# A change to a kernel

A Trainium2 kernel in raw Bass. Each change is traced through the code before it is run; then its result is given, and at the end why.

## The inputs

From the reference program:

~~~python
kernel_name = 'mk_conv_attn_hybrid_d2_conv_nhwc384_r4_0fae6f'
~~~

The reference program's inputs, by name, type and shape:

~~~text
x: float32 [8, 32, 32, 96]
L0_conv_qkv_w: float32 [96, 288]
L0_conv_qkv_b: float32 [288]
L0_conv_proj_w: float32 [96, 96]
L0_conv_proj_b: float32 [96]
L0_conv_rel_pos_h: float32 [63, 16]
L0_conv_rel_pos_w: float32 [63, 16]
L1_attn_w_attn: float32 [96, 288]
L1_attn_w_proj: float32 [96, 96]
L1_ffn_gate_w: float32 [96, 4]
L1_ffn_gate_b: float32 [4]
L1_ffn_w1: float32 [4, 96, 384]
L1_ffn_b1: float32 [4, 384]
L1_ffn_w2: float32 [4, 384, 96]
L1_ffn_b2: float32 [4, 96]
~~~

## The kernel

This version passes the check below. Parts that the changes do not touch are left out, as marked.

~~~python
from contextlib import ExitStack
import concourse.bass as bass
from concourse import mybir
F32 = mybir.dt.float32
F32R = mybir.dt.float32r
BF16 = mybir.dt.bfloat16
ALU = mybir.AluOpType
ACT = mybir.ActivationFunctionType
AX = mybir.AxisListType.X
B, HS, WS, C = 8, 32, 32, 96
T = HS * WS
NH, HD = 6, 16
P = 128
NT = T // P
HALF = 512
NC = T // HALF
PAIRS = NH // 2
NE, HID = 4, 384
HJ = HID // P
GROUP = C // 32
SCALE = HD ** -0.5
BIG = 1.0e30
WIN = 2 * HS - 1
GN_EPS, LN_EPS, GATE_EPS = 1e-5, 1e-5, 1e-9
REL_STEP = 4
REL_FILLS = HS // (2 * REL_STEP)
ATT_FILLS = NH * NT
Q_SLOTS = (0, 0, 1, 1, 0, 2)
K_SLOTS = (0, 1, 0, 1, 2, 0)
C_ID, C_GRP, C_TIE, C_S1, C_S2, C_END = 0, 128, 224, 240, 241, 242
STAGES = ("p_gn", "p_qkv0", "gn", "attn1", "p_rel", "lead", "turn", "attn0", "qkv0", "attn0b", "norm", "mix")
LEAD = 8
QKV_AT = 2 * NT + 2
def max_cols(layer, t, kc):
    return max(0, min(HALF, (t + 1) * P - kc * HALF)) if layer else HALF
def max_steps(layer, heads):
    return [(h, t, kc) for h in heads for t in range(NT) for kc in range(NC) if max_cols(layer, t, kc)]
MAX_STEPS = {"attn0": max_steps(0, range(2, NH)), "attn1": max_steps(1, range(2, NH)), "lead": max_steps(0, range(2))}
PER_PAIR = [len(MAX_STEPS[s]) // (PAIRS - 1) for s in ("attn0", "attn1")]
LEAD_EARLY = 8
MAXES = [("max", i) for i in range(2 * NT)]
MIX = ([("up", 0), ("up", 1), ("rel", 0), ("down", 0), ("val0", 0), ("up", 2), ("down", 1), ("val0", 1), ("ln", 0), ("den", 0),
        ("rel", 1), ("up", 3), ("down", 2), ("up", 4), ("res", 0), ("down", 3), ("nrm", 0), ("rel", 2), ("up", 5), ("down", 4),
        ("up", 6), ("tr", 0), ("down", 5), ("rel", 3), ("up", 7), ("qk", 0), ("qk", 1), ("val", 0), ("lev", 0), ("val", 1),
        ("down", 6), ("up", 8), ("gate", 0), ("down", 7), ("back", 0), ("up", 9), ("down", 8), ("back", 1)]
       + MAXES[:2] + [("up", 10)] + MAXES[2:4] + [("down", 9)] + MAXES[4:6] + [("up", 11), ("back", 2)] + MAXES[6:8]
       + [("down", 10)] + MAXES[8:10] + [("down", 11)] + MAXES[10:12] + [("back", 3)] + MAXES[12:])
def there(stage, kind):
    if stage in ("p_gn", "p_qkv0", "p_rel"):
        return kind == "first"
    if stage in ("gn", "qkv0", "rel"):
        return kind in ("first", "second", "body")
    if stage in ("attn1", "turn", "norm", "a"):
        return kind != "first"
    return kind != "last"
def parts(kind):
    return [p for p in ("rel", "a", "next_mix") if there(p, kind)]
def part_of(what):
    return "a" if what[0] in ("up", "down", "back", "gate") else "rel" if what[0] in ("rel", "val0") else "next_mix"
def steps(stage, kind):
    return [x for x in MIX if part_of(x) in parts(kind)]
def fills(stage, kind):
    return [x for x in steps(stage, kind) if x[0] in ("up", "max", "res", "tr", "qk", "val", "val0")]
def by_act(what):
    return what[0] in ("up", "tr", "val", "val0")
_ATT = {"attn0": 1, "attn1": 1}
_PROJ = {"norm": 1, "next_mix": 1}
_DEN = {"turn": 1, "next_mix": 1}
_GN = {"p_gn": 1, "gn": 1}
_QKV0 = {"p_qkv0": 1, "qkv0": 1}
_LEVELS = {"p_qkv0": 2, "qkv0": 2, "next_mix": 2}
_NORMS = {**_GN, **_PROJ}
INCS = {
    "xt_in": {"gn": 16}, "x0_in": {"attn0": 16}, "out_done": {"a": 16},
    "gstat": _GN, "xnt_gn": _GN,
    "var_ready": _NORMS, "ln_var": _NORMS, "rs0": _NORMS,
    "t_full": {"p_qkv0": 4, "attn1": ATT_FILLS, "attn0": QKV_AT, "qkv0": 2,
               "attn0b": ATT_FILLS - QKV_AT, "rel": 2, "a": NE * HJ, "next_mix": 6 + 2 * NT},
    "s_full": {**{s: len(m) for s, m in MAX_STEPS.items()}, "norm": 4, "a": 2 * NE},
    "m_full": {"attn1": PAIRS, "lead": 1, "attn0": PAIRS - 1, "a": 1},
    "gsum_full": _GN, "gsum_free": _GN,
    "y_full": {"a": NE},
    "o_free": {s: PAIRS for s in _ATT},
    "lvl1": _LEVELS, "lvl2": _LEVELS, "lvl3": {"p_qkv0": 2, "qkv0": 2, "next_mix": 1},
    "lvl3_k1": {"next_mix": 1}, "wide3": {"p_qkv0": 2, "qkv0": 2},
    "spill_q": {"p_qkv0": 32, "qkv0": 32, "next_mix": 16}, "spill_k": {"p_qkv0": 32, "qkv0": 32, "next_mix": 16},
    "qr_in": {"p_qkv0": 96, "qkv0": 96}, "ab_in": {"p_qkv0": 384, "qkv0": 384},
    "l1_in": {"next_mix": 192}, "l1_first": {"next_mix": 192},
    "rel_full": {"p_rel": REL_FILLS, "rel": REL_FILLS}, "rel_free": {"p_rel": REL_FILLS, "rel": REL_FILLS},
    "rel_lead": {"p_rel": 4 * REL_FILLS, "rel": 4 * REL_FILLS},
    "rowmax": {"attn1": PAIRS - 1, "lead": 1, "attn0": PAIRS - 1},
    "negmax_in": {"attn1": 16 * PAIRS, "lead": 16, "attn0": 16 * (PAIRS - 1)},
    "p_used": {s: ATT_FILLS for s in _ATT},
    "h_used": {"a": NE * (HJ - 1)},
    "au_in": {s: 128 * PAIRS for s in _ATT},
    "lnl": _DEN, "il0": _DEN, "att_ready": _DEN, "xn_tok_ready": _PROJ,
    "gate_max_ready": {"a": 1}, "gate_exp_ready": {"a": 1},
    "pool_chain": {"turn": 4},
    "dve_chain": {"p_gn": 8, "gn": 8, "norm": 8, "a": 12, "next_mix": 10},
}
for _r in "tsmy":
    INCS[f"{_r}_free"] = dict(INCS[f"{_r}_full"])
INCS["ta_free"] = {"p_qkv0": 2, "rel": 2, "a": NE * HJ, "next_mix": 3}
INCS["r_free"] = {"qkv0": 2}
INCS["t_free"] |= {"p_qkv0": 2, "qkv0": 0, "rel": 0, "a": 0, "next_mix": 3 + 2 * NT}
START = 2
def kind_of(it):
    if it is None:
        return "first"
    return "body" if not isinstance(it, int) else {0: "second", B - 2: "pre"}.get(it, "last")
def incs(sem, stage, kind):
    table = INCS[sem]
    if stage == "mix":
        return sum(table.get(p, 0) for p in parts(kind))
    return table.get(stage, 0) if there(stage, kind) else 0
def before(sem, stage, kind):
    return sum(incs(sem, s, kind) for s in STAGES[:STAGES.index(stage)])
def total(sem, kind):
    return before(sem, "mix", kind) + incs(sem, "mix", kind)
PER = {s: total(s, "body") for s in INCS}
def upto(sem, it, stage, n):
    kind = kind_of(it)
    here = START + before(sem, stage, kind) + n
    if it is None:
        return here
    here += total(sem, "first")
    if kind == "second":
        return here
    if kind == "last":
        return here + total(sem, "second") + (B - 3) * PER[sem] + total(sem, "pre")
    return it * PER[sem] + (total(sem, "second") - PER[sem] + here)
def att_t(layer, n):
    return ("attn0b", n - QKV_AT) if layer == 0 and n >= QKV_AT else (f"attn{layer}", n)
def att_m(layer, p):
    return ("attn1", p) if layer else ("attn0", p - 1) if p else ("lead", 0)
def next_layer0(it):
    return kind_of(it) in ("first", "second", "body")
def next_lead(it):
    return kind_of(it) != "last"
def t_slot(stage, n):
    return n % 2
def s_bank(stage, n):
    return n % 2
def q_from(layer, kt):
    return kt * P if layer else 0
def build(nc, x_tok, x_t, consts, hots, masks, w_qkv0, b_qkv0, w_p0, b_p0, rel_h, rel_w, w_qkv1, w_p1, gate_w, gate_b,
          w1, b1, w2, b2, out):
    with ExitStack() as ctx:
        def sb(name, shape, dt=F32):
            return ctx.enter_context(nc.sbuf_tensor(name, shape, dt))
        def ps(name, shape):
            return ctx.enter_context(nc.psum_tensor(name, shape, F32))
        sems = {n: ctx.enter_context(nc.semaphore(n)) for n in INCS}
        xt_in = sems["xt_in"]
        x0_in = sems["x0_in"]
        out_done = sems["out_done"]
        gstat = sems["gstat"]
        xnt_gn = sems["xnt_gn"]
        var_ready = sems["var_ready"]
        ln_var = sems["ln_var"]
        rs0 = sems["rs0"]
        t_full = sems["t_full"]
        s_full = sems["s_full"]
        m_full = sems["m_full"]
        y_full = sems["y_full"]
        o_free = sems["o_free"]
        lvl1 = sems["lvl1"]
        lvl2 = sems["lvl2"]
        lvl3 = sems["lvl3"]
        pool_chain = sems["pool_chain"]
        lvl3_k1 = sems["lvl3_k1"]
        wide3 = sems["wide3"]
        spill_q = sems["spill_q"]
        spill_k = sems["spill_k"]
        qr_in = sems["qr_in"]
        ab_in = sems["ab_in"]
        l1_in = sems["l1_in"]
        l1_first = sems["l1_first"]
        rel_lead, rel_full, rel_free = sems["rel_lead"], sems["rel_full"], sems["rel_free"]
        rowmax = sems["rowmax"]
        gsum_full, gsum_free = sems["gsum_full"], sems["gsum_free"]
        negmax_in = sems["negmax_in"]
        p_used = sems["p_used"]
        ta_free = sems["ta_free"]
        h_used = sems["h_used"]
        au_in = sems["au_in"]
        lnl = sems["lnl"]
        il0 = sems["il0"]
        att_ready = sems["att_ready"]
        xn_tok_ready = sems["xn_tok_ready"]
        gate_max_ready = sems["gate_max_ready"]
        gate_exp_ready = sems["gate_exp_ready"]
        dve_chain = sems["dve_chain"]
        t_free, r_free = sems["t_free"], sems["r_free"]
        s_free = sems["s_free"]
        m_free = sems["m_free"]
        y_free = sems["y_free"]
        const_in = ctx.enter_context(nc.semaphore("const_in"))
        setup = ctx.enter_context(nc.semaphore("setup"))
        first_x = ctx.enter_context(nc.semaphore("first_x"))
        cst = sb("cst", [P, C_END])
        ident = cst[:, C_ID:C_ID + P]
# ... lines 203 to 222 left out
        xf = sb("xf", [C + 1, T])
# ... lines 224 to 260 left out
        scr = nc.dram_tensor("scr", [C, 2, 3, T], BF16).ap()
        scr32 = nc.dram_tensor("scr32", [C, 4, T], F32).ap()
        scr_d = scr.rearrange("(h d) s l t -> d s l h t", d=HD)
        scr1 = nc.dram_tensor("scr1", [C, 2, 3, T], BF16).ap()
# ... lines 265 to 283 left out
            def fill_slots(dst, src_d, s, slots, heads, done):
                for n, l in enumerate(slots):
                    sp.dma_start(dst[n * HD:(n + 1) * HD, heads, :], src_d[:, s, l, heads]).then_inc(done, 16)
            def gather(it, layer, p):
                sp.wait_ge(o_free, upto("o_free", it, f"attn{layer}", p + 1))
                for hh in range(2):
                    for c in range(NC):
                        h, j = 2 * p + hh, 32 * (2 * hh + c)
                        rows, cols = slice(h * HD, (h + 1) * HD), slice(c * HALF, (c + 1) * HALF)
                        sp.dma_start(au[rows, cols], ot[j:j + HD, p, :]).then_inc(au_in, 16)
                        sp.dma_start(lb[rows, cols], ot[j + HD:j + 2 * HD, p, :]).then_inc(au_in, 16)
            def spill_levels(it, st):
                sp.wait_ge(lvl3, upto("lvl3", it, st, 1))
                sp.dma_start(scr[:, 0], split[:, 0]).then_inc(spill_q, 16)
                sp.wait_ge(lvl3, upto("lvl3", it, st, 2))
                sp.dma_start(scr[:, 1], split[:, 1]).then_inc(spill_k, 16)
                sp.wait_ge(spill_q, upto("spill_q", it, st, 16))
                fill_slots(qr, scr_d, 0, Q_SLOTS, slice(0, NH), qr_in)
            def spill_wide(it, st):
                sp.wait_ge(wide3, upto("wide3", it, st, 1))
                sp.dma_start(scr32[:, 0:2], qb_raw[0:C, 0:2, :]).then_inc(spill_q, 16)
                sp.wait_ge(wide3, upto("wide3", it, st, 2))
                sp.dma_start(scr32[:, 2:4], qb_raw[0:C, 2:4, :]).then_inc(spill_k, 16)
                sp.wait_ge(spill_q, upto("spill_q", it, st, 32))
                sp.wait_ge(spill_k, upto("spill_k", it, st, 32))
            def operands0(heads):
                fill_slots(qa, scr_d, 0, Q_SLOTS[:4], heads, ab_in)
                fill_slots(ka, scr_d, 1, K_SLOTS[:4], heads, ab_in)
                for n in range(2):
                    rows = slice(64 + n * HD, 64 + (n + 1) * HD)
                    sp.dma_start(qb_raw[rows, heads, :], scr32_d[:, n, heads]).then_inc(ab_in, 16)
                    sp.dma_start(kb_raw[rows, heads, :], scr32_d[:, 3 - n, heads]).then_inc(ab_in, 16)
            def slots1(it):
                sp.wait_ge(lvl3, upto("lvl3", it, "mix", 1))
                sp.dma_start(scr1[:, 0], split[:, 0]).then_inc(spill_q, 16)
                sp.wait_ge(lvl3_k1, upto("lvl3_k1", it, "mix", 1))
                sp.dma_start(scr1[:, 1], split[:, 1]).then_inc(spill_k, 16)
                sp.wait_ge(spill_q, upto("spill_q", it, "mix", 16))
                fill_slots(qr, scr1_d, 0, Q_SLOTS, slice(0, 2), l1_first)
                sp.wait_ge(spill_k, upto("spill_k", it, "mix", 16))
                fill_slots(kr, scr1_d, 1, K_SLOTS, slice(0, 2), l1_first)
                fill_slots(qr, scr1_d, 0, Q_SLOTS, slice(2, NH), l1_in)
                fill_slots(kr, scr1_d, 1, K_SLOTS, slice(2, NH), l1_in)
            def load_x(row):
                sp.dma_start(xg[0:C, :], x_t[row]).then_inc(xt_in, 16)
            def attention1(it):
                if next_layer0(it):
                    load_x(it + 2)
                for p in range(PAIRS):
                    gather(it, 1, p)
# ... lines 334 to 347 left out
            def store(it, row):
                sp.wait_ge(y_free, upto("y_free", it, "mix", NE))
                sp.dma_start(out[row], x2[:, :, :]).then_inc(out_done, 16)
# ... lines 351 to 374 left out
        def _(pe):
            mm = nc.tensor.matmul
            def take_t(it, stage, n):
                pe.wait_ge(t_free, upto("t_free", it, stage, n - 1))
                return psT[:, t_slot(stage, n), :]
            def take_mixed(it, stage, what):
                all_fills = fills(stage, kind_of(it))
                n = all_fills.index(what)
                until = all_fills[:n - 1] if n >= 2 else []
                act = len([x for x in until if by_act(x)])
                if until and by_act(until[-1]):
                    pe.wait_ge(ta_free, upto("ta_free", it, stage, act))
                else:
                    pe.wait_ge(t_free, upto("t_free", it, stage, len(until) - act))
                return psT[:, t_slot(stage, n), :]
            def qk(layer, o, s):
                k, w, x = C + 1 - layer, wqkv[layer], (xg, xnt)[layer]
                for c in range(NC):
                    last = mm(o[0:C, c * HALF:(c + 1) * HALF], w[0:k, s * C:(s + 1) * C],
                              x[0:k, c * HALF:(c + 1) * HALF], start=True, stop=True)
                last.then_inc(t_full, 1)
            def val(layer, o, half):
                k, w, x = C + 1 - layer, wqkv[layer], (xg, xnt)[layer]
                for i in range(4):
                    t = 4 * half + i
                    last = mm(o[:, i * C:(i + 1) * C], x[0:k, t * P:(t + 1) * P], w[0:k, 2 * C:3 * C],
                              start=True, stop=True)
                last.then_inc(t_full, 1)
            def bias(it, stage, g):
                pe.wait_ge(rel_free, upto("rel_free", it, stage, g))
                o = psOM[:, :, :].rearrange("p b f -> p (b f)")
                q_cols = qr[0:C, :, :].rearrange("c h (a b) -> c h a b", b=WS)
                for i in range(REL_STEP):
                    for u in range(2):
                        r = REL_STEP * (2 * g + u) + i
                        window = slice(HS - 1 - r, 2 * HS - 1 - r)
                        j = 2 * HS * u
                        mm(o[j:j + HS, 256 * i:256 * i + NH * WS], relt[:, 0, window], qr[0:C, :, r * WS:(r + 1) * WS],
                           start=True, stop=True)
                        last = mm(o[j + HS:j + 2 * HS, 256 * i:256 * i + NH * HS], relt[:, 1, window],
                                  q_cols[:, :, :, r], start=True, stop=True)
                last.then_inc(rel_full, 1)
            def max_scores(it, st, fill):
                h, t, kc = MAX_STEPS[st][fill]
                layer = 1 if st == "attn1" else 0
                n = max_cols(layer, t, kc)
                pe.wait_ge(s_free, upto("s_free", it, st, fill - 1))
                bank = psS[:, s_bank(st, fill), :]
                q, k, rows = ((qa, ka, P), (qr, kr, C))[layer]
                diagonal = layer == 1 and (t + 1) * P <= (kc + 1) * HALF
                last = mm(bank[:, 0:n], q[0:rows, h, t * P:(t + 1) * P], k[0:rows, h, kc * HALF:kc * HALF + n],
                          start=True, stop=not diagonal)
                if diagonal:
                    last = mm(bank[:, n - P:n], ident_b[:, :], mask_q[:, :], start=False, stop=True)
                last.then_inc(s_full, 1)
            def transpose_max(it, layer, p):
                ms, n = att_m(layer, p)
                if layer == 1 and p == 0:
                    pe.wait_ge(t_free, upto("t_free", it, ms, 0))
                else:
                    pe.wait_ge(rowmax, upto("rowmax", it, ms, p if layer else n + 1))
                pe.wait_ge(m_free, upto("m_free", it, ms, n))
                mm(psM[0:2 * NT, 0:P], mrow[:, p % 2, :], ident, is_transpose=True, start=True,
                   stop=True).then_inc(m_full, 1)
            def attention(it, layer):
                st, v = f"attn{layer}", vs[layer]
                def scores(p, kt, hh, between):
                    h, q0, ks = 2 * p + hh, q_from(layer, kt), slice(kt * P, (kt + 1) * P)
                    ts, n = att_t(layer, (p * NT + kt) * 2 + hh)
                    if ts == "attn0b" and n < 2 and next_layer0(it):
                        pe.wait_ge(r_free, upto("r_free", it, "qkv0", n + 1))
                        o = psT[:, t_slot(ts, n), :]
                    else:
                        o = take_t(it, ts, n)
                    for c in range(NC):
                        a, b = max(q0, c * HALF), (c + 1) * HALF
                        if a < b:
                            if layer == 0:
                                mm(o[:, a:b], ka[:, h, ks], qa[:, h, a:b], start=True, stop=False)
                                last = mm(o[:, a:b], kb[:, h, ks], qb[:, h, a:b], start=False, stop=True)
                            else:
                                last = mm(o[:, a:b], kr[:, h, ks], qr[:, h, a:b], start=True, stop=a != q0)
                                if a == q0:
                                    last = mm(o[:, a:a + P], ident_b[:, :], mask_k[:, :], start=False, stop=True)
                        if c == NC - 1:
                            last.then_inc(t_full, 1)
                        between()
                def values(p, kt):
                    q0 = q_from(layer, kt)
                    if kt == 0:
                        pe.wait_ge(o_free, upto("o_free", it, st, p))
                    for hh in range(2):
                        ts, n = att_t(layer, (p * NT + kt) * 2 + hh)
                        pe.wait_ge(t_free, upto("t_free", it, ts, n + 1))
                        for c in range(NC):
                            a, j = max(q0, c * HALF), 32 * (2 * hh + c)
                            if a >= (c + 1) * HALF:
                                continue
                            end = NT if layer == 0 else (c + 1) * HALF // P
                            last = mm(psO[j:j + 2 * HD, a - c * HALF:HALF], v[:, kt, 2 * p + hh, :],
                                      probs[:, (2 * kt + hh) % 4, a:(c + 1) * HALF], start=kt == 0, stop=kt == end - 1)
                        last.then_inc(p_used, 1)
                n = PER_PAIR[layer]
                lead = layer == 1 and next_lead(it)
                if layer == 1:
                    pe.wait_ge(y_free, upto("y_free", it, st, 0))
                    transpose_max(it, 1, 0)
                    pe.wait_ge(l1_in, upto("l1_in", it, "attn1", 0))
                    for fill in range(LEAD):
                        max_scores(it, st, fill)
                for p in range(PAIRS):
                    next_q = layer == 0 and p == 1 and next_layer0(it)
                    skip = LEAD if layer == 1 and p == 0 else 0
                    ahead = [(st, f) for f in range(p * n + skip, (p + 1) * n)] if p + 1 < PAIRS else []
                    if lead and p:
                        early = range(LEAD_EARLY) if p == 1 else range(LEAD_EARLY, len(MAX_STEPS["lead"]))
                        ahead += [("lead", f) for f in early]
                    points, sent = [0], [0]
                    def between():
                        points[0] += 1
                        until = min(len(ahead), len(ahead) * points[0] // (5 * (NT - 2)))
                        for stage, fill in ahead[sent[0]:until]:
                            if stage == "lead" and fill == 0:
                                pe.wait_ge(ab_in, upto("ab_in", it, "lead", 0))
                            max_scores(it, stage, fill)
                        sent[0] = until
                    if layer == 0:
                        pe.wait_ge(negmax_in, upto("negmax_in", it, st, 16 * p))
                    else:
                        pe.wait_ge(negmax_in, upto("negmax_in", it, st, 16 * (p + 1)))
                    for kt in range(NT):
                        for hh in range(2):
                            scores(p, kt, hh, between)
                        if kt >= 1:
                            values(p, kt - 1)
                        between()
                        if kt == 0 and next_q:
                            next_qkv(it, "qkv0")
                        if kt == 0 and layer == 1 and p == 1 and next_layer0(it):
                            group_means(it, "gn")
                        if kt == NT - 2 and p + 1 < PAIRS:
                            transpose_max(it, layer, p + 1)
                        elif kt == NT - 2 and lead:
                            transpose_max(it, 0, 0)
                        if layer == 0 and p == PAIRS - 1 and it is not None:
                            if kt == 1:
                                res_norm(it)
                            elif kt == NT - 2:
                                tr_norm(it)
                    values(p, NT - 1)
            def res_norm(it):
                pe.wait_ge(att_ready, upto("att_ready", it, "turn", 1))
                for b in range(NC):
                    pe.wait_ge(s_free, upto("s_free", it, "norm", b - 1))
                    for i in range(4):
                        t = 4 * b + i
                        last = mm(psS[:, b, i * C:(i + 1) * C], att[0:C, t * P:(t + 1) * P], wp[1][:, :], start=True,
                                  stop=True)
                    last.then_inc(s_full, 1)
            def tr_norm(it):
                pe.wait_ge(xn_tok_ready, upto("xn_tok_ready", it, "norm", 1))
                for b in range(NC):
                    pe.wait_ge(s_free, upto("s_free", it, "norm", b + 1))
                    for i in range(4):
                        last = mm(psS[0:C, b, i * P:(i + 1) * P], xn_tok[:, 4 * b + i, :], ident, is_transpose=True,
                                  start=True, stop=True)
                    last.then_inc(s_full, 1)
            def res(it, stage, layer):
                k = C + 1 - layer
                pe.wait_ge(att_ready, upto("att_ready", it, stage, 1))
                o = take_mixed(it, stage, ("res", layer))
                for t in range(NT):
                    a = (t // 4) * HALF + (t % 4) * C
                    last = mm(o[:, a:a + C], att[0:k, t * P:(t + 1) * P], wp[layer][0:k, :], start=True, stop=True)
                last.then_inc(t_full, 1)
            def tr(it, stage, layer):
                pe.wait_ge(xn_tok_ready, upto("xn_tok_ready", it, stage, 1))
                o = take_mixed(it, stage, ("tr", layer))
                for t in range(NT):
                    last = mm(o[0:C, t * P:(t + 1) * P], xn_tok[:, t, :], ident, is_transpose=True, start=True,
                              stop=True)
                last.then_inc(t_full, 1)
            def gate_scores(it):
                pe.wait_ge(m_free, upto("m_free", it, "mix", 0))
                pe.wait_ge(rel_free, upto("rel_free", it, "mix", incs("rel_free", "mix", kind_of(it))))
                for t in range(NT):
                    last = mm(psM[:, t * NE:(t + 1) * NE], xf[:, t * P:(t + 1) * P], gw[:, :], start=True, stop=True)
                last.then_inc(m_full, 1)
            def up(it, stage, n):
                if n == 0:
                    pe.wait_ge(s_free, upto("s_free", it, stage, 0))
                o, (x, j) = take_mixed(it, stage, ("up", n)), divmod(n, HJ)
                a = x * HID + j * P
                for c in range(NC):
                    last = mm(o[:, c * HALF:(c + 1) * HALF], w1s[:, a:a + P], xf[:, c * HALF:(c + 1) * HALF],
                              start=True, stop=True)
                last.then_inc(t_full, 1)
            def down(it, stage, n):
                x, j = divmod(n, HJ)
                if j == 0:
                    pe.wait_ge(s_free, upto("s_free", it, stage, 2 * x))
                fs = fills(stage, kind_of(it))
                written = len([f for f in fs[:fs.index(("up", n)) + 1] if by_act(f)])
                pe.wait_ge(ta_free, upto("ta_free", it, stage, written))
                for c in range(NC):
                    last = mm(psS[0:C, c, :], w2s[:, n, :], hbuf[:, n % 4, c * HALF:(c + 1) * HALF], start=j == 0,
                              stop=j == HJ - 1)
                    if j == HJ - 1:
                        last.then_inc(s_full, 1)
                    elif c == NC - 1:
                        last.then_inc(h_used, 1)
            def back(it, stage, x):
                i = x
                pe.wait_ge(s_free, upto("s_free", it, stage, 2 * i + 2))
                pe.wait_ge(y_free, upto("y_free", it, stage, i))
                if i == 0:
                    pe.wait_ge(m_free, upto("m_free", it, stage, 1))
                    pe.wait_ge(o_free, upto("o_free", it, stage, 0))
                for t in range(NT):
                    last = mm(psOM[:, t // 4, (t % 4) * C:(t % 4 + 1) * C], yts[x % 2][:, t * P:(t + 1) * P],
                              ident[0:C, 0:C], is_transpose=True, start=True, stop=True)
                last.then_inc(y_full, 1)
            def first_maxima(it, stage, i):
                o, (h, t) = take_mixed(it, stage, ("max", i)), divmod(i, NT)
                q, k, rows, layer = qr, kr, C, 1
                for c in range(NC):
                    n = max_cols(layer, t, c)
                    if not n:
                        continue
                    diagonal = layer == 1 and n < HALF or (t + 1) * P == (c + 1) * HALF and layer == 1
                    last = mm(o[:, c * HALF:c * HALF + n], q[0:rows, h, t * P:(t + 1) * P],
                              k[0:rows, h, c * HALF:c * HALF + n], start=True, stop=not diagonal)
                    if diagonal:
                        last = mm(o[:, c * HALF + n - P:c * HALF + n], ident_b[:, :], mask_q[:, :], start=False,
                                  stop=True)
                last.then_inc(t_full, 1)
            def mix(it):
                for what, n in steps("mix", kind_of(it)):
                    if what == "gate":
                        gate_scores(it)
                    elif what == "val0":
                        val(0, take_mixed(it, "mix", (what, n)), n)
                    elif what == "rel":
                        if n == 0:
                            pe.wait_ge(qr_in, upto("qr_in", it, "mix", 0))
                            pe.wait_ge(o_free, upto("o_free", it, "mix", 0))
                            pe.wait_ge(m_free, upto("m_free", it, "mix", 0))
                        bias(it, "mix", n)
                    elif what == "up":
                        up(it, "mix", n)
                    elif what == "down":
                        down(it, "mix", n)
                    elif what == "back":
                        back(it, "mix", n)
                    elif what == "res":
                        res(it, "mix", n)
                    elif what == "tr":
                        tr(it, "mix", n)
                    elif what == "qk":
                        if n == 0:
                            fs = fills("mix", kind_of(it))
                            written = len([f for f in fs[:fs.index(("tr", 0)) + 1] if by_act(f)])
                            pe.wait_ge(ta_free, upto("ta_free", it, "mix", written))
                        qk(1, take_mixed(it, "mix", ("qk", n)), n)
                    elif what == "val":
                        val(1, take_mixed(it, "mix", ("val", n)), n)
                    elif what == "max":
                        if n == 0:
                            pe.wait_ge(l1_first, upto("l1_first", it, "mix", 192))
                        first_maxima(it, "mix", n)
            def group_means(it, st):
                pe.wait_ge(gstat, upto("gstat", it, st, 1))
                mm(psM[0:C, 256:258], group, gst[:, :], start=True, stop=True).then_inc(gsum_full, 1)
            def next_qkv(it, st):
                pe.wait_ge(xnt_gn, upto("xnt_gn", it, "gn" if st == "qkv0" else "p_gn", 1))
                for s in range(2):
                    qk(0, take_t(it, st, s), s)
                if st == "p_qkv0":
                    for b in range(2):
                        val(0, take_t(it, st, 2 + b), b)
                    pe.wait_ge(ta_free, upto("ta_free", it, st, 2))
            def prologue():
                group_means(None, "p_gn")
                next_qkv(None, "p_qkv0")
                pe.wait_ge(qr_in, upto("qr_in", None, "p_rel", 0))
                for g in range(REL_FILLS):
                    bias(None, "p_rel", g)
                group_means(None, "gn")
                pe.wait_ge(ab_in, upto("ab_in", None, "lead", 0))
                pe.wait_ge(rel_free, upto("rel_free", None, "lead", 0))
                for fill in range(len(MAX_STEPS["lead"])):
                    max_scores(None, "lead", fill)
                transpose_max(None, 0, 0)
            pe.wait_ge(const_in, 16 * len(loads))
            pe.wait_ge(setup, n_setup)
            prologue()
            attention(None, 0)
            mix(None)
            attention(0, 1)
            attention(0, 0)
            mix(0)
            with pe.Fori(1, B - 2) as it:
                attention(it, 1)
                attention(it, 0)
                mix(it)
            attention(B - 2, 1)
            attention(B - 2, 0)
            mix(B - 2)
            attention(B - 1, 1)
            res_norm(B - 1)
            tr_norm(B - 1)
            mix(B - 1)
        def rel_views(dst, base, g, u):
            j = 2 * HS * u
            o = psOM[j:j + 2 * HS, :, :].rearrange("p b (i r) -> p (b i) r", r=256)[:, :, 0:NH * HS]
            r = slice(REL_STEP * (2 * g + u), REL_STEP * (2 * g + u + 1))
            return ((dst[base:base + HS].rearrange("p h (a b) -> p a h b", b=WS)[:, r],
                     o[0:HS].rearrange("p i (h b) -> p i h b", h=NH)),
                    (dst[base + HS:base + 2 * HS].rearrange("p h (a b) -> p h a b", b=WS)[:, :, :, r],
                     o[HS:2 * HS].rearrange("p i (h a) -> p h a i", h=NH)))
        @block.scalar
        def _(act):
            A = nc.scalar.activation
            def rstd_guess(it, stage, v, lnv, y):
                act.wait_ge(var_ready, upto("var_ready", it, stage, 1))
                A(lnv, v, ACT.Ln).then_inc(ln_var, 1)
                act.wait_ge(ln_var, upto("ln_var", it, stage, 1))
                A(y, lnv, ACT.Exp, scale=-0.5).then_inc(rs0, 1)
            def exp_table():
                nc.scalar.preload_act_table_set("natural_log_exp_and_others")
            def levels_a(it, stage, layer, s):
                n = s if layer == 0 else fills(stage, kind_of(it)).index(("qk", s))
                if s == 0:
                    act.wait_ge(spill_q, upto("spill_q", it, stage, 0))
                    act.wait_ge(spill_k, upto("spill_k", it, stage, 0))
                act.wait_ge(t_full, upto("t_full", it, stage, n + 1))
                A(split[:, s, 0, :], psT[0:C, t_slot(stage, n), :], ACT.Copy, scale=(1.0, SCALE)[s]).then_inc(lvl1, 1)
            def keep_values(it, stage, layer, b):
                n = 2 + b if stage == "p_qkv0" else fills(stage, kind_of(it)).index(("val" if layer else "val0", b))
                act.wait_ge(t_full, upto("t_full", it, stage, n + 1))
                A(vs[layer][:, 4 * b:4 * b + 4, :, 0:HD],
                  psT[:, t_slot(stage, n), 0:4 * C].rearrange("p (t h d) -> p t h d", t=4, h=NH),
                  ACT.Copy).then_inc(ta_free, 1)
            def levels_b(it, stage, layer, s):
                if stage == "qkv0":
                    act.wait_ge(r_free, upto("r_free", it, stage, s + 1))
                else:
                    freed = s + 1
                    if layer == 1:
                        fs = fills(stage, kind_of(it))
                        freed = len([f for f in fs[:fs.index(("qk", s)) + 1] if not by_act(f)])
                    act.wait_ge(t_free, upto("t_free", it, stage, freed))
                A(split[:, s, 1, :], res_of[s][0:C, :], ACT.Copy).then_inc(lvl2, 1)
            def levels_c(it, stage, s):
                act.wait_ge(lvl1, upto("lvl1", it, stage, s + 1))
                A(wide[:, 2 * s, :], split[:, s, 0, :], ACT.Copy)
                act.wait_ge(lvl3, upto("lvl3", it, stage, s + 1))
                A(wide[:, 2 * s + 1, :], split[:, s, 2, :], ACT.Copy).then_inc(wide3, 1)
            def neg_max(it, layer, p):
                ms, n = att_m(layer, p)
                act.wait_ge(m_full, upto("m_full", it, ms, n + 1))
                act.wait_ge(negmax_in, upto("negmax_in", it, ms, 16 * max(p - 1, 0) if layer else 0))
                A(negm[layer][:, p % 2, :], psM[0:2 * NT, 0:P], ACT.Copy, scale=-1.0).then_inc(m_free, 1)
                act.wait_ge(m_free, upto("m_free", it, ms, n + 1))
                row = (qb_raw, qr)[layer][C:C + 1, 2 * p:2 * p + 2, :]
                act.dma_start(row.rearrange("o h (t q) -> o (h t) q", q=P),
                              negm_raw[layer][:, p % 2, :]).then_inc(negmax_in, 16)
            def attention(it, layer):
                st = f"attn{layer}"
                def evacuate(p):
                    if layer == 0 and p == 0 and it is not None:
                        act.wait_ge(att_ready, upto("att_ready", it, "attn0", 0))
                    act.wait_ge(p_used, upto("p_used", it, st, 2 * NT * (p + 1)))
                    act.wait_ge(au_in, upto("au_in", it, st, 0))
                    A(ot[:, p, :], psO, ACT.Copy).then_inc(o_free, 1)
# ... lines 750 to 752 left out
                for p in range(PAIRS):
                    next_q = layer == 0 and next_layer0(it)
                    for kt in range(NT):
# ... lines 756 to 773 left out
                        if kt == 2 and p == 0 and layer == 0 and it is not None:
                            den(it, "turn")
                        if layer == 0 and p == PAIRS - 1 and it is not None and kt == 2:
                            rstd_guess(it, "norm", sm[:, 5, :], sm[:, 6, :], sm[:, 7, :])
# ... lines 778 to 783 left out
                evacuate(PAIRS - 1)
            def den(it, stage):
                act.wait_ge(au_in, upto("au_in", it, stage, 0))
                act.wait_ge(lvl3, upto("lvl3", it, stage, 0))
                A(il[:, :], lb[:, :], ACT.Ln).then_inc(lnl, 1)
                act.wait_ge(lnl, upto("lnl", it, stage, 1))
                A(il[:, :], il[:, :], ACT.Exp, scale=-1.0).then_inc(il0, 1)
            def rel(it, stage, g):
                if g == 0:
                    act.wait_ge(spill_q, upto("spill_q", it, stage, 0))
                    act.wait_ge(spill_k, upto("spill_k", it, stage, 0))
                act.wait_ge(rel_full, upto("rel_full", it, stage, g + 1))
                for u in range(2):
                    rows, cols = rel_views(qa, 64, g, u)
                    A(rows[0], rows[1], ACT.Copy).then_inc(rel_lead, 1)
                    A(cols[0], cols[1], ACT.Copy).then_inc(rel_lead, 1)
            def tr(it, stage, layer):
                n = fills(stage, kind_of(it)).index(("tr", layer))
                act.wait_ge(t_full, upto("t_full", it, stage, n + 1))
                A(xnt[0:C, :], psT[0:C, t_slot(stage, n), :], ACT.Copy).then_inc(ta_free, 1)
            def gelu(it, stage, n):
                fill = fills(stage, kind_of(it)).index(("up", n))
                used = n - 4
                done = used // HJ
                if done >= 0 and used % HJ == HJ - 1:
                    act.wait_ge(s_full, upto("s_full", it, stage, 2 * (done + 1)))
                elif done >= 0:
                    act.wait_ge(h_used, upto("h_used", it, stage, (HJ - 1) * done + used % HJ + 1))
                act.wait_ge(t_full, upto("t_full", it, stage, fill + 1))
                A(hbuf[:, n % 4, :], psT[:, t_slot(stage, fill), :], ACT.Gelu).then_inc(ta_free, 1)
            def expert_out(it, stage, x):
                i = x
                act.wait_ge(y_full, upto("y_full", it, stage, max(i - 1, 0)))
                for c in range(NC):
                    act.wait_ge(s_full, upto("s_full", it, stage, 2 * i + c + 1))
                    A(yts[x % 2][:, c * HALF:(c + 1) * HALF], psS[0:C, c, :], ACT.Identity,
                      bias=b2s[:, x:x + 1]).then_inc(s_free, 1)
            def mix(it):
                for what, n in steps("mix", kind_of(it)):
                    if what == "gate":
                        act.wait_ge(gate_max_ready, upto("gate_max_ready", it, "mix", 1))
                        A(g4[:, 1], g4[:, 0], ACT.Exp).then_inc(gate_exp_ready, 1)
                    elif what == "val0":
                        keep_values(it, "mix", 0, n)
                    elif what == "rel":
                        rel(it, "mix", n)
                    elif what == "up":
                        gelu(it, "mix", n)
                    elif what == "down" and n % HJ == HJ - 1:
                        expert_out(it, "mix", n // HJ)
                    elif what == "ln":
                        exp_table()
                        den(it, "mix")
                    elif what == "nrm":
                        exp_table()
                        rstd_guess(it, "mix", sm[:, 5, :], sm[:, 6, :], sm[:, 7, :])
                    elif what == "tr":
                        tr(it, "mix", n)
                    elif what == "qk":
                        levels_a(it, "mix", 1, n)
                    elif what == "val":
                        keep_values(it, "mix", 1, n)
                    elif what == "lev":
                        for s in range(2):
                            levels_b(it, "mix", 1, s)
# ... lines 849 to 860 left out
            for g in range(REL_FILLS):
                rel(None, "p_rel", g)
            rstd_guess(None, "gn", gm[:, 3:4], gm[:, 4:5], gm[:, 5:6])
            neg_max(None, 0, 0)
# ... lines 865 to 876 left out
            attention(B - 1, 1)
            den(B - 1, "turn")
            rstd_guess(B - 1, "norm", sm[:, 5, :], sm[:, 6, :], sm[:, 7, :])
            mix(B - 1)
        @block.gpsimd
        def _(pool):
            def level3(it, stage):
                for s in range(1 if stage == "mix" else 2):
                    pool.wait_ge(lvl2, upto("lvl2", it, stage, s + 1))
                    nc.gpsimd.tensor_tensor(split[:, s, 2, :], res_of[s][0:C, :], split[:, s, 1, :],
                                            ALU.subtract).then_inc(lvl3, 1)
            def den(it):
                g = nc.gpsimd
                pool.wait_ge(il0, upto("il0", it, "turn", 1))
# ... lines 891 to 900 left out
            level3(None, "mix")
            den(0)
            level3(0, "qkv0")
            level3(0, "mix")
            with pool.Fori(1, B - 2) as it:
                den(it)
                level3(it, "qkv0")
                level3(it, "mix")
            den(B - 2)
            level3(B - 2, "mix")
            den(B - 1)
        @block.vector
        def _(dve):
            V = nc.vector
            done = [0]
            def ready(ins):
                done[0] += 1
                ins.then_inc(setup, 1)
                dve.wait_ge(setup, done[0])
# ... lines 920 to 943 left out
            def link(it, stage, ins):
                key = (kind_of(it), stage)
                count[key] = count.get(key, 0) + 1
                ins.then_inc(dve_chain, 1)
                dve.wait_ge(dve_chain, upto("dve_chain", it, stage, count[key]))
            def newton(it, stage, v, y, tmp, out):
                dve.wait_ge(rs0, upto("rs0", it, stage, 1))
                link(it, stage, V.tensor_tensor(tmp, y, y, ALU.mult))
                link(it, stage, V.tensor_tensor(tmp, tmp, v, ALU.mult))
                link(it, stage, V.tensor_scalar(tmp, tmp, -0.5, 1.5, ALU.mult, ALU.add))
                link(it, stage, V.tensor_tensor(out, y, tmp, ALU.mult))
# ... lines 955 to 970 left out
            def group_var(it, st):
                dve.wait_ge(gsum_full, upto("gsum_full", it, st, 1))
                V.tensor_scalar(gm[:, 0:2], psM[0:C, 256:258], 0.25, None, ALU.mult).then_inc(gsum_free, 1)
                dve.wait_ge(gsum_free, upto("gsum_free", it, st, 1))
                link(it, st, V.scalar_tensor_tensor(out=gm[:, 2:3], in0=gm[:, 0:1], scalar=gm[:, 0:1], in1=gm[:, 1:2],
                                                op0=ALU.mult, op1=ALU.subtract))
                V.tensor_scalar(gm[:, 3:4], gm[:, 2:3], -1.0, GN_EPS, ALU.mult, ALU.add).then_inc(var_ready, 1)
            def group_norm(it, st):
                newton(it, st, gm[:, 3:4], gm[:, 5:6], gm[:, 6:7], gm[:, 7:8])
                V.tensor_scalar(xg[0:C, :], xg[0:C, :], gm[:, 0:1], gm[:, 7:8], ALU.subtract,
                                ALU.mult).then_inc(xnt_gn, 1)
            def residual(it, stage, layer, s):
                n = s if layer == 0 else fills(stage, kind_of(it)).index(("qk", s))
                dve.wait_ge(lvl1, upto("lvl1", it, stage, s + 1))
                if layer == 0 and s == 1:
                    dve.wait_ge(att_ready, upto("att_ready", it, stage, 0))
                V.scalar_tensor_tensor(out=res_of[s][0:C, :], in0=psT[0:C, t_slot(stage, n), :],
                                       scalar=(1.0, SCALE)[s], in1=split[:, s, 0, :], op0=ALU.mult,
                                       op1=ALU.subtract).then_inc(r_free if stage == "qkv0" else t_free, 1)
            def maxima(it, st, fills):
                layer = 1 if st == "attn1" else 0
                for fill in fills:
# ... lines 993 to 995 left out
                    V.reduce_max(mx[layer][:, p % 2, (h % 2) * NT + t, kc:kc + 1],
                                 psS[:, s_bank(st, fill), 0:max_cols(layer, t, kc)], AX).then_inc(s_free, 1)
                    if (fill + 1) % PER_PAIR[layer] == 0:
                        dve.wait_ge(s_free, upto("s_free", it, st, fill + 1))
                        dve.wait_ge(m_full, upto("m_full", it, st, max(p - 1, 0)))
                        V.tensor_tensor(mrow[:, p % 2, :], mx[layer][:, p % 2, :, 0], mx[layer][:, p % 2, :, 1],
                                        ALU.max).then_inc(rowmax, 1)
            def den(it, st):
                dve.wait_ge(il0, upto("il0", it, st, 1))
                link(it, st, V.tensor_tensor(lb[:, :], lb[:, :], il[:, :], ALU.mult))
                link(it, st, V.scalar_tensor_tensor(out=il[:, :], in0=lb[:, :], scalar=2.0, in1=il[:, :],
                                                op0=ALU.subtract, op1=ALU.mult))
                V.scalar_tensor_tensor(out=att[0:C, :], in0=il[:, :], scalar=-1.0, in1=au[:, :], op0=ALU.mult,
                                       op1=ALU.mult).then_inc(att_ready, 1)
            def res(it, st, layer):
                old, new = ((x0, x1), (x1, x2))[layer]
                new_b, old_b = (x[:, :, :].rearrange("p (b t) c -> p b (t c)", b=NC) for x in (new, old))
                if layer == 0:
                    dve.wait_ge(x0_in, upto("x0_in", it, st, 0))
                    n = fills(st, kind_of(it)).index(("res", layer))
                    dve.wait_ge(t_full, upto("t_full", it, st, n + 1))
                    o = psT[:, t_slot(st, n), :].rearrange("p (b r) -> p b r", b=NC)[:, :, 0:4 * C]
# ... lines 1018 to 1020 left out
                else:
                    dve.wait_ge(out_done, upto("out_done", it, st, 0))
                    for b in range(NC):
                        dve.wait_ge(s_full, upto("s_full", it, st, b + 1))
                        V.tensor_tensor(new_b[:, b], psS[:, b, 0:4 * C], old_b[:, b], ALU.add).then_inc(s_free, 1)
                    dve.wait_ge(s_free, upto("s_free", it, st, 2))
                for t in range(NT):
                    ins = V.bn_stats(st6[:, t, :], new[:, t, :])
# ... lines 1029 to 1038 left out
                V.tensor_scalar(sm[:, 5, :], sm[:, 4, :], LN_EPS, None, ALU.add).then_inc(var_ready, 1)
            def nrm(it, st, layer):
                new = (x1, x2)[layer]
                newton(it, st, sm[:, 5, :], sm[:, 7, :], sm[:, 9, :], sm[:, 10, :])
                for t in range(NT):
                    ins = V.tensor_scalar(xn_tok[:, t, :], new[:, t, :], sm[:, 8, t:t + 1], sm[:, 10, t:t + 1],
                                          ALU.subtract, ALU.mult)
                ins.then_inc(xn_tok_ready, 1)
# ... lines 1047 to 1050 left out
                def over(row):
                    return row.unsqueeze(2).to_broadcast([P, NT, NE])
# ... lines 1053 to 1073 left out
            def first_maxima(it, st, n):
                fill = fills(st, kind_of(it)).index(("max", n))
                cols = (n % NT + 1) * P
                if n == 0:
                    dve.wait_ge(m_full, upto("m_full", it, st, 0))
                dve.wait_ge(t_full, upto("t_full", it, st, fill + 1))
                V.reduce_max(mrow[:, 0, n:n + 1], psT[:, t_slot(st, fill), 0:cols], AX).then_inc(t_free, 1)
            def expert_add(it, stage, x):
                i = x
                dve.wait_ge(y_full, upto("y_full", it, stage, i + 1))
                dve.wait_ge(y_free, upto("y_free", it, stage, i))
                for t in range(NT):
                    y = psOM[:, t // 4, (t % 4) * C:(t % 4 + 1) * C]
                    ins = V.scalar_tensor_tensor(out=x2[:, t, :], in0=y, scalar=g4[:, 0, t, x:x + 1],
                                                 in1=x2[:, t, :], op0=ALU.mult, op1=ALU.add)
                ins.then_inc(y_free, 1)
            def norm(it):
                res(it, "norm", 1)
                nrm(it, "norm", 1)
                for b in range(NC):
                    dve.wait_ge(s_full, upto("s_full", it, "norm", 2 + b + 1))
                    V.tensor_copy(xf[0:C, b * HALF:(b + 1) * HALF], psS[0:C, b, :]).then_inc(s_free, 1)
            def rel(it, stage, g):
                for u in range(2):
                    views = zip(rel_views(qa, 64, g, u), rel_views(qb, 0, g, u))
                    for i, (lead, rest) in enumerate(views):
                        dve.wait_ge(rel_lead, upto("rel_lead", it, stage, 4 * g + 2 * u + i + 1))
                        ins = V.tensor_tensor(rest[0], rest[1], lead[0], ALU.subtract)
                ins.then_inc(rel_free, 1)
            def mix(it):
                st = "mix"
                for what, n in steps(st, kind_of(it)):
                    if what == "gate":
                        gates(it)
                        dve.wait_ge(m_free, upto("m_free", it, st, 1))
                    elif what == "rel":
                        rel(it, st, n)
                    elif what == "back":
                        expert_add(it, st, n)
                    elif what == "den":
                        den(it, st)
                    elif what == "res":
                        res(it, st, n)
                    elif what == "nrm":
                        nrm(it, st, n)
                    elif what == "qk":
                        residual(it, st, 1, n)
                    elif what == "lev":
                        dve.wait_ge(lvl2, upto("lvl2", it, st, 2))
                        V.tensor_tensor(split[:, 1, 2, :], res_of[1][0:C, :], split[:, 1, 1, :],
# ... lines 1124 to 1140 left out
            def attention0(it):
                per = PER_PAIR[0]
                if next_layer0(it):
                    ahead = per + per * 5 // (5 * (NT - 2))
                    maxima(it, "attn0", range(ahead))
                    for s in range(2):
                        residual(it, "qkv0", 0, s)
                    maxima(it, "attn0", range(ahead, 2 * per))
                else:
                    maxima(it, "attn0", range(2 * per))
# ... lines 1151 to 1155 left out
            for g in range(REL_FILLS):
                rel(None, "p_rel", g)
            group_stats(None, "gn")
            group_var(None, "gn")
# ... lines 1160 to 1193 left out
def _hots(np):
    key = np.arange(T)
    return np.concatenate([key[None, :] // WS == np.arange(HS)[:, None],
                           key[None, :] % WS == np.arange(WS)[:, None]]).astype(np.float32)
def _masks(np):
    i, j = np.arange(P)[:, None], np.arange(P)[None, :]
    return np.concatenate([np.where(j > i, -BIG, 0), np.where(i > j, -BIG, 0)], 1).astype(np.float32)
def kernel(x, L0_conv_qkv_w, L0_conv_qkv_b, L0_conv_proj_w, L0_conv_proj_b, L0_conv_rel_pos_h, L0_conv_rel_pos_w,
# ... lines 1202 to 1205 left out
    def table(r):
        return np.tile(np.asarray(r)[::-1].T, (len(K_SLOTS), 1))
# ... lines 1208 to 1222 left out
    args = [nc.dram_tensor(n, a.shape, mybir.dt.from_np(a.dtype), kind="ExternalInput").ap()
            for n, a in arrays.items()]
    out = nc.dram_tensor("out", (B, P, NT, C), F32, kind="ExternalOutput").ap()
# ... lines 1226 to 1230 left out
~~~

## The check

Each version is built for the chip and then run in the instruction-level simulator with its race detector on. The run must end, and the outputs must be finite and agree with the reference within bounds. A version can fail by a data race, a semaphore race, a deadlock, NaN or inf, wrong values, a read of memory that it has not written, or a refusal by the build. The simulator fills memory that was never written with NaN and refuses most reads of bytes that still belong to an earlier tile.

## Change 1, to the kernel above

~~~diff
--- before.py
+++ after.py
@@ -39,12 +39,13 @@
 PER_PAIR = [len(MAX_STEPS[s]) // (PAIRS - 1) for s in ("attn0", "attn1")]
 LEAD_EARLY = 8
 MAXES = [("max", i) for i in range(2 * NT)]
-MIX = ([("up", 0), ("up", 1), ("rel", 0), ("down", 0), ("val0", 0), ("up", 2), ("down", 1), ("val0", 1), ("ln", 0), ("den", 0),
-        ("rel", 1), ("up", 3), ("down", 2), ("up", 4), ("res", 0), ("down", 3), ("nrm", 0), ("rel", 2), ("up", 5), ("down", 4),
-        ("up", 6), ("tr", 0), ("down", 5), ("rel", 3), ("up", 7), ("qk", 0), ("qk", 1), ("val", 0), ("lev", 0), ("val", 1),
-        ("down", 6), ("up", 8), ("gate", 0), ("down", 7), ("back", 0), ("up", 9), ("down", 8), ("back", 1)]
-       + MAXES[:2] + [("up", 10)] + MAXES[2:4] + [("down", 9)] + MAXES[4:6] + [("up", 11), ("back", 2)] + MAXES[6:8]
-       + [("down", 10)] + MAXES[8:10] + [("down", 11)] + MAXES[10:12] + [("back", 3)] + MAXES[12:])
+MIX = ([("val0", 0), ("val0", 1)] + [("rel", g) for g in range(4)]
+       + [("ln", 0), ("gate", 0), ("up", 0), ("up", 1), ("den", 0), ("down", 0), ("up", 2), ("down", 1), ("res", 0),
+          ("up", 3), ("down", 2), ("up", 4), ("down", 3), ("nrm", 0), ("back", 0), ("up", 5), ("down", 4),
+          ("up", 6), ("tr", 0), ("down", 5), ("up", 7), ("qk", 0), ("qk", 1), ("down", 6), ("val", 0), ("lev", 0), ("val", 1),
+          ("back", 1), ("up", 8), ("down", 7), ("up", 9), ("down", 8), ("up", 10), ("back", 2), ("down", 9)]
+       + MAXES[:2] + [("up", 11)] + MAXES[2:4] + [("down", 10)] + MAXES[4:6] + [("down", 11)] + MAXES[6:8] + [("back", 3)]
+       + MAXES[8:])
 def there(stage, kind):
     if stage in ("p_gn", "p_qkv0", "p_rel"):
         return kind == "first"
@@ -555,6 +556,7 @@
                               stop=True)
                 last.then_inc(t_full, 1)
             def gate_scores(it):
+                pe.wait_ge(s_free, upto("s_free", it, "mix", 0))
                 pe.wait_ge(m_free, upto("m_free", it, "mix", 0))
                 pe.wait_ge(rel_free, upto("rel_free", it, "mix", incs("rel_free", "mix", kind_of(it))))
                 for t in range(NT):
~~~

### Trace

1. The diff by hunk.
- Hunk 1 replaces the static list `MIX`. `val0` and all four `rel` come first, then `ln`, `gate`, and the `up`/`down` chain with `den`, `res`, `nrm`, `tr`, `qk`, `val` and `lev` inside it. `back` 0 to 2 come earlier, and `max` is interleaved later. It touches the psT slots (fill index mod 2), psOM/psM, psS, hbuf, yts, g4, and the counts on `t_free`, `ta_free`, `t_full`, `s_free`, `y_free`, `m_free` and `h_used`.
- Hunk 2 adds `pe.wait_ge(s_free, upto("s_free", it, "mix", 0))` at the head of `gate_scores`.

2. Membership. The list holds up 0..11, down 0..11, back 0..3, rel 0..3, val0/val/qk 0..1, one each of ln, den, res, nrm, tr, lev and gate, and max 0..15 (2+2+2+2+8). Nothing is lost or doubled, so every total in `INCS` stands.

3. Fill numbering, body kind: val0 = 0,1; up0..up2 = 2,3,4; res = 5; up3..up6 = 6..9; tr = 10; up7 = 11; qk = 12,13; val = 14,15; up8..up10 = 16..18; max0,1 = 19,20; up11 = 21; max2..15 = 22..35. `take_mixed` waits for the release of fill n-2.
- up1 (n=3): the earlier list is both val0, so it waits for ta_free +2.
- up11 (n=21): fill 19 is max0. The non-ACT fills up to it are res, qk0, qk1 and max0, so it waits for t_free +4.
- val0 (n=0) and val0 1 (n=1): t_free at mix +0, meaning all attention fills are released.

The counts fit only if ACT and DVE release in list order. Both walk `steps("mix", ...)`, so they do.

4. Does the hand-over to attn1 keep its parity? `take_t` for n=0 waits for t_free minus one and takes slot 0. The body has 36 fills, first has 24 and pre has 34, all even, and each ends in max fills. The penultimate fill is therefore the last user of slot 0. `transpose_max` also waits for the full t_free beforehand.

5. Is xf ready for the earlier gate? `norm` writes it with `V.tensor_copy(xf[0:C, ...]).then_inc(s_free, 1)`. Previously `up` n=0 carried that wait ahead of the gate. Now the gate is first, and the added wait covers both norm copies. The `s_free` line in `up` remains.

6. psM for the gate. `bias` writes both banks of psOM. The gate follows rel 3 and waits for rel_free with all four (zero in pre and last), plus m_free mix +0 for the last transpose's reader. `back` 0 next writes psOM, waiting for `m_free ... 1` and o_free. DVE gate work sits at its own `gate` step. The body of `gates` is left out; its scratch rows cannot be checked.

7. Do gate and den block each other? ACT runs ln, gate, up0. DVE runs rel 3, gate, den. PE runs rel 3, gate, up0, up1, down0, up2, down1, res. ACT's `den` needs au_in and lvl3 from earlier stages only. DVE's gate needs the PE gate, then the ACT exp. ACT gets there after Ln/Exp, which do not wait on DVE's den. DVE den then takes il0, and PE res takes att_ready. No cycle appears.

8. rel first. `bias` g waits for rel_free g, released by DVE's rel g-1, which waits for rel_lead from ACT. ACT's g=0 waits for spill_q and spill_k of qkv0, which depend on wide3. ACT's printed mix starts directly with the step loop, so that work precedes it. The SP attention lines are partly left out. qr is overwritten by `slots1` only after lvl3, which descends from qk, later than rel 3 on PE.

9. vs[0] is written by `keep_values` after t_full of val0. Those matmuls follow the last `values` on PE, and the Trainium skill's TensorE page says matmuls complete in program order, so the old probabilities-times-values reads are done. xg is reloaded in attention1, after slots1's waits on lvl3, also behind val0.

10. hbuf with four slots.
- up4 waits for h_used 1, down0 (earlier in PE order).
- up6: used=2, so s_full +2, down2 (earlier).
- up8: used=4, h_used 4 = downs 0,1,3,4.
- up11: used=7, h_used 6 = downs 0,1,3,4,6,7; down7 precedes up9.

Every down n follows its up n: down6 follows up7, down9 follows up10, down10 and down11 follow up11. Their ta_free counts cover the act fills up to up n.

11. psS and back.
- down3 waits for s_free +2, given by expert_out 0 at down2. down6 needs +4 (down5), down9 +6 (down8).
- back0 needs s_free +2; down2 comes before it.
- back1 needs +4 and y_free 1; down5 and DVE back0 come before it.
- back2 follows down8, and back3 follows down11.

yts has two buffers. expert_out 2 waits for y_full 1, back0, which PE issues before down8. expert_out 3 waits for y_full 2, back1. Both earlier.

12. Could DVE in back0 hold up something PE needs first? DVE runs nrm, back0, qk0. nrm needs rs0 from ACT nrm, which needs var_ready from DVE's res. ACT reaches nrm after gelu of up4 and expert_out 0, both fed by earlier PE items. PE's tr needs xn_tok_ready, given before DVE's back0, and PE's back0 is ahead of tr. At lev, ACT waits for t_free of qk0/qk1 and DVE waits for lvl2. ACT's val 0 before it needs only qk0 released.

13. att, il and sm. den still precedes res and qk, so il and the residual buffers keep their order. sm rows written by res are used by nrm with only back0's predecessors between; the gate is no longer near either. `link` counts in emission order with the same totals, 12 and 10.

14. Maxima. max0 waits for l1_first 192, which comes from slots1 after lvl3 and lvl3_k1. Both come from lev, well ahead. mrow's first write waits for m_full mix +0, every earlier transpose. max and back alternate identically on PE and DVE.

15. Shared semaphores. s_free passes from DVE (norm) to ACT (expert_out) and back. ACT's first increment comes after down2, behind the PE wait for mix +0. Back3 waits for all eight before attn1. In t_free, DVE's first mix increment (res) follows PE's wait at fill 0. Neither count can be met by a foreign increment.

16. Kinds. first has no `a`: val0, rel, ln, den, res, nrm and so on, the same relative order as before for the fills. last has only gate, up, down and back; its gate wait on s_free covers norm.

17. Weighing. Slot counts, buffer reuse and cross-engine order all close on printed lines. The riskiest new access is the gate matmul reading xf before any `up`, closed by the added `s_free` wait. The remaining doubt is scratch shared inside the left-out `gates` body. The forecast is a pass.

Verdict before the run: it passes the check (chance of passing: 88 in 100).

### Result

The version passed the check. It also gave the right result on a Trainium2 chip.

## Why change 1 passed

A near version failed with a data race:

~~~text
RaceCondition: Single-core race (core 0)
READ(xf) without proper synchronization with prior op WRITE(xf) which is DVE instruction #2286, but this READ is only synchronized with DVE instructions through #2285.
Prior Instruction I-11845 : DVE TensorCopy wait:S[s_full]>=1181 out=[dt.float32@xf_set:[[1024, 96], [1, 512]]] in=[dt.float32@psS_set:[[1024, 96], [1, 512]]]  update:S[s_free]++1
Current Instruction I-6034 :  PE Matmult wait:S[rel_free]>=34 out=[dt.float32@psOM_set+512:[[1024, 128], [1, 4]]] in=[dt.float32@gw_set:[[4, 97], [1, 4]], dt.float32@xf_set:[[1024, 97], [1, 128]]] start_tensor_calc=True stop_tensor_calc=True tile_size=(128, 128) tile_position=(0, 0) 
~~~

From that version to this one:

~~~diff
--- before.py
+++ after.py
@@ -557,4 +557,5 @@
                 last.then_inc(t_full, 1)
             def gate_scores(it):
+                pe.wait_ge(s_free, upto("s_free", it, "mix", 0))
                 pe.wait_ge(m_free, upto("m_free", it, "mix", 0))
                 pe.wait_ge(rel_free, upto("rel_free", it, "mix", incs("rel_free", "mix", kind_of(it))))
~~~

The riskiest move is the gate. In the old list `("up", 0)` came first, and its `pe.wait_ge(s_free, upto("s_free", it, stage, 0))` put every later xf reader on PE behind the two `tensor_copy` writes in `norm`. The new list puts `("gate", 0)` ahead of every `up`, and `gate_scores` reads `xf[:, t * P:(t + 1) * P]`. The added `s_free` wait at mix +0 covers both copies.

The near version lacks only that line, and its message names the pair: PE Matmult reading gw and xf against DVE TensorCopy writing xf from psS. The numbers place it. `s_full>=1181` is 2 + 96 + 6·156 + 144 + 3, the first copy in iteration 6 = B-2, kind "pre". There `incs("rel_free", "mix", kind_of(it))` is 0, so the Matmult's `rel_free>=34` (2 + 8 + 6·4) was already due from the previous iteration. It says nothing about `norm`. In "second" and "body" the four `rel` steps follow `norm` on DVE, so the same wait likely orders the copies there (inferred from the code). In "last" the gap would be the same (not run).

The rule that a read must be synchronized with the prior write comes from the message. The other moves keep to list-derived counts, with each producer ahead of its consumer.

The trace in hindsight. The forecast was right. Step 5 decided it, by naming the lost `up` wait and the added line. It did not notice that the `rel_free` wait gives no cover only in "pre" and "last"; step 6 did record the zero there.

Step 13 is false in "the gate is no longer near either". In the old list 15 entries stood between `("nrm", 0)` and the gate; now six stand between the gate and `("res", 0)`, and on DVE only `den`. The gate moved nearer.

The fill numbers, `hbuf` counts and `s_free`/`y_free` counts recount correctly. Steps 6 and 17 left open the scratch inside the left-out `gates` body. Step 8 rested on partly left-out SP lines. The pass in the simulator and the right result on the chip settle these doubts for this version.

To carry over. When a schedule list is reordered, find which step carried the wait for a shared buffer and check that the new first reader has it, in each loop kind separately: a wait whose count adds zero in the tail kinds may order the body and nothing there.
